# A change to a kernel

A Trainium2 kernel in raw Bass. Each change is traced through the code before it is run; then its result is given, and at the end why.

## The inputs

From the reference program:

~~~python
kernel_name = 'mk_prb_d4_jaxref_r8_0833a0'
~~~

The reference program's inputs, by name, type and shape:

~~~text
L0_attn_X: float32 [8, 256, 256]
L0_attn_Wq: float32 [256, 256]
L0_attn_bq: float32 [256]
L0_attn_Wk: float32 [256, 256]
L0_attn_bk: float32 [256]
L0_attn_Wv: float32 [256, 256]
L0_attn_bv: float32 [256]
L0_attn_Wo: float32 [256, 256]
L0_attn_bo: float32 [256]
L0_ffn_Wg: float32 [16, 256]
L0_ffn_W1: float32 [16, 176, 256]
L0_ffn_W3: float32 [16, 176, 256]
L0_ffn_W2: float32 [16, 256, 176]
L0_ffn_Ws1: float32 [352, 256]
L0_ffn_Ws3: float32 [352, 256]
L0_ffn_Ws2: float32 [256, 352]
L1_attn_Wq: float32 [256, 2048]
L1_attn_Wk: float32 [256, 512]
L1_attn_Wv: float32 [256, 512]
L1_attn_Wo: float32 [2048, 256]
L1_ffn_w_gate_up: float32 [2048, 256]
L1_ffn_w_down: float32 [256, 1024]
L2_attn_Wq: float32 [256, 256]
L2_attn_Wk: float32 [256, 256]
L2_attn_Wv: float32 [256, 256]
L2_attn_Wo: float32 [256, 256]
L2_attn_norm_w: float32 [256]
L2_ffn_norm_w: float32 [256]
L2_ffn_gate_w: float32 [32, 256]
L2_ffn_w13: float32 [32, 256, 256]
L2_ffn_w2: float32 [32, 128, 256]
L2_ffn_shared_gate_w: float32 [256, 128]
L2_ffn_shared_up_w: float32 [256, 128]
L2_ffn_shared_down_w: float32 [128, 256]
L3_attn_Wq: float32 [256, 256]
L3_attn_bq: float32 [256]
L3_attn_Wk: float32 [256, 256]
L3_attn_bk: float32 [256]
L3_attn_Wv: float32 [256, 256]
L3_attn_bv: float32 [256]
L3_attn_Wo: float32 [256, 256]
L3_attn_bo: float32 [256]
L3_ffn_router_w: float32 [64, 256]
L3_ffn_router_bias: float32 [64]
L3_ffn_gate_w: float32 [64, 64, 256]
L3_ffn_up_w: float32 [64, 64, 256]
L3_ffn_down_w: float32 [64, 256, 64]
L3_ffn_sh_gate_w: float32 [2, 256, 256]
L3_ffn_sh_up_w: float32 [2, 256, 256]
L3_ffn_sh_down_w: float32 [2, 256, 256]
~~~

## The kernel

This version passes the check below. Parts that the changes do not touch are left out, as marked.

~~~python
from contextlib import ExitStack
import numpy as np
import concourse.bass as bass
from concourse import mybir
STAGES = "0a,0f,1a,1f,2a,2f,3a,3f".split(",")
ALU = mybir.AluOpType
ACT = mybir.ActivationFunctionType
F32 = mybir.dt.float32
BF16 = mybir.dt.bfloat16
F32R = mybir.dt.float32r
I32 = mybir.dt.int32
AX_X = mybir.AxisListType.X
P = 128
D = 256
KD = D // P
SEQ = 256
NB = 8
TOK = NB * SEQ
NT = TOK // P
QT = SEQ // P
# ... lines 21 to 23 left out
SMALL = ("wq", "wk", "wv", "wo", "bq", "bk", "bv", "bo")
CONSTS = ("ident", "cmask", "cmask01", "before", "ones")
class Chain:
    def __init__(self, eng, sem, base=0):
        self.eng, self.sem, self.base, self.count = eng, sem, base, 0
# ... lines 29 to 32 left out
class Space:
    def __init__(self, nc, ctx, name):
        self.nc, self.ctx, self.name = nc, ctx, name
        self.sems = []
        ctx.callback(self.close)
    def sb(self, name, shape, dtype=F32):
        return self.ctx.enter_context(self.nc.sbuf_tensor(f"{self.name}_{name}", shape, dtype))
    def ps(self, name, shape, dtype=F32):
        return self.ctx.enter_context(self.nc.psum_tensor(f"{self.name}_{name}", shape, dtype))
    def sem(self, name):
        self.sems.append(self.nc.alloc_semaphore(name=f"{self.name}_{name}"))
        return self.sems[-1]
    def close(self):
# ... lines 46 to 55 stand in the diff
    with nc.Block() as block:
        @block.gpsimd
        def _(pool):
            nc.gpsimd.memset(zeros[:, :], 0.0).then_inc(zeroed, 1)
        @block.sync
        def _(sync):
# ... lines 62 to 67 stand in the diff
            for at in range(0, rows.shape[1], step):
                sync.dma_start(rows[:, at:at + step], zeros[:, :]).then_inc(cleared, 16)
def store(nc, out, const):
    with ExitStack() as ctx:
        store_all(nc, Space(nc, ctx, "store"), out, const)
# ... lines 73 to 79 left out
def normalize(nc, name, src, const, xn, xT, eps, rms, w_dram=None, add_src=False):
    with ExitStack() as ctx:
        sp = Space(nc, ctx, name)
# ... lines 83 to 97 left out
        w_in = sp.sem("w_in")
        chain = sp.sem("chain")
        ident = const["ident"]
        with nc.Block() as block:
# ... lines 102 to 144 left out
            def _(act):
                act.wait_ge(chain, 1)
                act.wait_ge(var_ready, 1)
                nc.scalar.activation(std[:, :], tmp[:, :], ACT.Sqrt, bias=epsb[:, 0:1]).then_inc(std_ready, 1)
                if w_dram is not None:
                    act.wait_ge(w_in, 16)
                for t in range(NT):
                    act.wait_ge(turned, t + 1)
                    if w_dram is None:
                        nc.scalar.activation(xT[:, :, t * P:(t + 1) * P], pT[t % 2][:, :, :],
                                             ACT.Copy).then_inc(copied, 1)
                    else:
                        for k in range(KD):
                            last = nc.scalar.activation(xT[:, k, t * P:(t + 1) * P], pT[t % 2][:, k, :],
                                                        ACT.Copy, scale=wcol[:, k:k + 1])
                        last.then_inc(copied, 1)
OOB = 65536.0
THR = 16
def dispatch_row(nc, xn, xg, n_rows, slot_d, t, j, dispatched):
    nc.gpsimd.indirect_dma_start(out=xg[:, :], out_offset=bass.IndirectOffsetOnAxis(ap=slot_d[:, t, j:j + 1], axis=0),
# ... lines 165 to 171 stand in the diff
        sp = Space(nc, ctx, name)
        w = sp.sb("w", [P, KD, E])
        bias = sp.sb("bias", [P, E])
# ... lines 175 to 204 left out
        w_in = sp.sem("w_in")
# ... lines 206 to 216 left out
        if blocks:
            passed = sp.sb("passed", [1, blocks[1], E])
            owner = sp.sb("owner", [1, blocks[1]])
        n_in = 4 + (bias_dram is not None)
        with nc.Block() as block:
            @block.sync
            def _(sync):
                sync.dma_start(w[:, :, :], w_dram).then_inc(w_in, 16)
                sync.dma_start(order[:, :], const["order_dram"][:, 0:E]).then_inc(w_in, 16)
                sync.dma_start(count_up[:, :], const["count_up_dram"]).then_inc(w_in, 16)
# ... lines 227 to 232 stand in the diff
            def _(pe):
                pe.wait_ge(w_in, 16 * n_in)
                for t in range(NT):
                    for k in range(KD):
                        last = nc.tensor.matmul(plog[t // per][:, t % per, :], xT[:, k, t * P:(t + 1) * P], w[:, k, :],
# ... lines 238 to 241 left out
                    nc.tensor.matmul(prank[i][:, :, :], const["before"][:, :], sel[:, i * per:(i + 1) * per, :],
                                     start=True, stop=True)
# ... lines 244 to 251 left out
            def _(dve):
# ... lines 253 to 266 left out
                def eight_best(to, of):
                    for t in range(NT):
                        nc.vector.max(to[:, t, :], of[:, t, :]).then_inc(chain, 1)
# ... lines 270 to 382 left out
def block_experts(nc, name, const, xn, wres, w_loaded, I, table, work, xg, y, slot, wt, K, wcol_dram=None,
                  y_out=None, rows_in=None):
    XR, YR, GR = 4, 4, 8
    parts = [(0, P)] if I == P else [(0, P), (P, I)]
# ... lines 387 to 393 left out
    with ExitStack() as ctx:
        sp = Space(nc, ctx, name)
# ... lines 396 to 423 left out
        def after(eng, sem, value):
            if value > 0:
                eng.wait_ge(sem, value)
        with nc.Block() as block:
# ... lines 428 to 455 left out
            def _(pe):
# ... lines 457 to 465 left out
                def turn_x(n):
                    after(pe, xT_ready, n - 1)
                    if work[n][0] == "routed":
                        r = turn[n]
                        pe.wait_ge(x_in[r % XR], 16 * (r // XR + 1))
                        rows = xs[r % XR][:, :]
                    else:
                        rows = xn[:, work[n][1], :]
# ... lines 474 to 513 left out
            def _(act):
                def copy_x(n):
# ... lines 516 to 519 left out
                    else:
                        for k in range(KD):
                            last = nc.scalar.activation(xgT[n % 2][:, k, :], pX[n % 2][:, k, :], ACT.Copy,
                                                        scale=wcol[:, k:k + 1])
# ... lines 524 to 581 left out
def gated_ffn(nc, name, const, xT, bank, n_pieces, cT=None, extra=None, combine=None):
# ... lines 583 to 588 left out
    with ExitStack() as ctx:
        sp = Space(nc, ctx, name)
# ... lines 591 to 613 left out
        w_in = [sp.sem(f"w_in{i}") for i in range(2)]
# ... lines 615 to 634 left out
        odd = n_pieces % 2
# ... lines 636 to 651 left out
        with nc.Block() as block:
            @block.sync
            def _(sync):
                def load(p, buf):
                    sync.dma_start(w[buf][:, :], bank[bass.ds(p, 1), :, :].rearrange("a p w -> p (a w)")
                                   ).then_inc(w_in[buf], 16)
                for half in range(2):
                    done = half * n_pieces
                    for buf in range(2):
                        if half:
                            sync.wait_ge(w_used, done - 1 + buf + (odd if buf == 0 else 0))
                        load(buf, buf)
                    if n_pieces // 2 > 1:
                        with sync.Fori(1, n_pieces // 2) as i:
                            for buf in range(2):
                                sync.wait_ge(w_used, 2 * i + (done + buf - 1))
                                load(2 * i + buf, buf)
                    if odd:
                        sync.wait_ge(w_used, done + n_pieces - 2)
                        load(n_pieces - 1, 0)
            @block.tensor
            def _(pe):
                def piece(half, p, buf, turn):
# ... lines 675 to 679 left out
                    def product(to, col, at, width):
                        parts = [(wp, xp, k) for k in range(KD) for wp, xp in ((wh, xh), (wh, xl), (wl, xh))]
# ... lines 682 to 758 left out
            if cT is not None:
                @block.gpsimd
                def _(pool):
                    def piece(half, p, buf, turn):
                        pool.wait_ge(w_in[buf], turn * 16 + 16 * (half * per_buf[buf] + 1))
                        pool.wait_ge(c_done, p * G + G * (half * n_pieces + 1 + (half and buf == 0 and odd)))
# ... lines 765 to 798 left out
            def _(dve):
# ... lines 800 to 830 left out
                for half in range(2):
                    def piece(p, buf, turn, more):
                        n = p + half * n_pieces
                        for g, (at, width) in enumerate(groups(half)):
# ... lines 835 to 840 left out
                            to = prod if cT is not None else hid[g]
# ... lines 842 to 864 left out
CAP = 32
# ... lines 866 to 869 left out
def slot_experts(nc, name, const, a, bank, xg, y, y_out, rows_in):
    NW, XR, YR = 4, 4, 4
    WB = KD * 2 * P + D
    S2 = 2 * CAP
    with ExitStack() as ctx:
        sp = Space(nc, ctx, name)
# ... lines 876 to 886 left out
        py = [sp.ps(f"py{i}", [P, 512]) for i in range(2)]
        pair_in = sp.sem("pair_in")
        w_in = [sp.sem(f"w_in{i}") for i in range(NW)]
# ... lines 890 to 901 left out
        def after(eng, sem, value):
            if value > 0:
                eng.wait_ge(sem, value)
        def cols(buf):
            return buf[:, 0:2 * S2].rearrange("p (j s) -> p j s", j=2)
        with nc.Block() as block:
# ... lines 908 to 926 left out
            def _(pe):
# ... lines 928 to 933 left out
                def hidden(q):
# ... lines 935 to 937 left out
                    for bank_of, at, done in ((pg, 0, g_done), (pu, P, u_done)):
# ... lines 939 to 944 left out
                        last.then_inc(done, 1)
# ... lines 946 to 997 left out
HS = 16
DH = D // HS
# ... lines 1000 to 1006 stand in the diff
    LEAD = 24
    ST = 3 * DH
# ... lines 1009 to 1018 stand in the diff
        v = sp.sb("v", [P, QT * KD, HC * VS])
        s = sp.sb("s", [P, RING, SC])
# ... lines 1021 to 1024 left out
        oT = [sp.sb(f"oT{i}", [P, KD, SEQ]) for i in range(2)]
        ring = [sp.ps(f"ring{i}", [P, 512]) for i in range(2)]
        ppT = [sp.ps(f"ppT{i}", [P, 512]) for i in range(2)]
# ... lines 1028 to 1041 stand in the diff
        s_done = sp.sem("s_done")
        max_ready = sp.sem("max_ready")
        exp_ready = sp.sem("exp_ready")
# ... lines 1045 to 1049 left out
        pv_done = sp.sem("pv_done")
        o_ready = sp.sem("o_ready")
        out_done = sp.sem("out_done")
# ... lines 1053 to 1065 stand in the diff
        SLOTS_ALL = range(-LEAD, NH + 4)
# ... lines 1067 to 1101 stand in the diff
                            sync.dma_start(to, of).then_inc(loaded, 16)
                    load(2 * c + 1, 0)
                    if c + 1 < NC:
# ... lines 1105 to 1113 stand in the diff
                    pool.wait_ge(inv_ready, H + 1)
                    for t, lo_, hi_ in spans:
                        rows = s[:, H % RING, lo_:hi_]
                        last = nc.gpsimd.tensor_tensor(rows, rows, rinv[:, H % RING, t:t + 1].broadcast_to([P, hi_ - lo_]),
                                                       ALU.mult)
                    last.then_inc(scaled, 1)
                    if H % 2:
                        send(H // 2)
            @block.tensor
            def _(pe):
# ... lines 1124 to 1135 stand in the diff
                    after(pe, hi_ready, sent["pieces"])
# ... lines 1137 to 1142 stand in the diff
                                                    wts["wv"][:, k, c * P:(c + 1) * P], start=(k == 0), stop=(k == KD - 1))
                    last.then_inc(v_done, 1)
                def scores(H):
# ... lines 1146 to 1157 stand in the diff
                        last = nc.tensor.transpose(ppT[H % 2][:, i * P:(i + 1) * P], s[:, H % RING, i * P:(i + 1) * P],
                                                   ident[:, :])
                    last.then_inc(turned, 1)
                def values(H):
                    b, h = divmod(H, HS)
                    c, j = divmod(h, HC)
                    pe.wait_ge(odd_copied if H % 2 else even_copied, H // 2 + 1)
                    if j == 0:
                        pe.wait_ge(v_ready, KD * b + c + 1)
                        after(pe, o_ready, b - 1)
                    first, final = j == 0, j == HC - 1
                    nc.tensor.matmul(pv[b % 2][:, c, :], v[:, c, j * P:(j + 1) * P], pT[H % 2][:, 0:SEQ],
                                     start=first, stop=final, skip_group_check=True)
                    last = nc.tensor.matmul(pv[b % 2][:, c, P:SEQ], v[:, KD + c, j * P:(j + 1) * P],
                                            pT[H % 2][:, SEQ:SC], start=False, stop=final, skip_group_check=True)
# ... lines 1173 to 1178 stand in the diff
                        for k in range(KD):
# ... lines 1180 to 1186 stand in the diff
                    i = piece_at(slot)
                    if i is not None:
                        piece(i)
                    if 0 <= slot < NH:
                        turn(slot)
                    for c in range(KD):
                        b = batch_at(slot - HC * c, 6)
                        if b is not None:
                            project_values(b, c)
                    b = batch_at(slot - HS - 2, 0)
                    if b is not None:
                        output(b)
                    if 0 <= slot - 1 < NH:
                        values(slot - 1)
            @block.scalar
            def _(act):
# ... lines 1203 to 1211 stand in the diff
                    j = H % RING
                    for t, lo_, hi_ in spans:
                        last = nc.scalar.activation(s[:, j, lo_:hi_], s[:, j, lo_:hi_], ACT.Exp, scale=-1.0,
                                                    bias=nmax[:, j, t:t + 1], accum_out=rsum[:, j, t:t + 1])
                    last.then_inc(exp_ready, 1)
                def copy_p(H):
                    act.wait_ge(turned, H + 1)
                    nc.scalar.activation(pT[0][:, :], ppT[0][:, 0:SC], ACT.Copy).then_inc(even_copied, 1)
                def copy_o(b):
# ... lines 1221 to 1227 stand in the diff
                    i = piece_at(slot)
                    if i is not None:
                        round_piece(i)
                    if 0 <= slot < NH and slot % 2 == 0:
                        copy_p(slot)
                    b = batch_at(slot - HS, 0)
                    if b is not None:
                        copy_o(b)
            @block.vector
            def _(dve):
# ... lines 1238 to 1245 stand in the diff
                    after(dve, pv_done, KD * (b - 1) + c + 1)
                    to = v[:, :, :].rearrange("p (t k) (j s) -> p t k j s", t=QT, j=HC)[:, :, c, :, 0:DH]
                    nc.vector.tensor_tensor(to, pj[:, 0:QT * P].rearrange("p (t j d) -> p t j d", t=QT, d=DH),
                                            bvb[:, c * P:(c + 1) * P].rearrange("p (j d) -> p j d", d=DH).unsqueeze(1)
                                            .broadcast_to([P, QT, HC, DH]), ALU.add).then_inc(v_ready, 1)
                def maxima(H):
# ... lines 1252 to 1254 left out
                    for t, lo_, hi_ in spans:
                        last = nc.vector.tensor_tensor_reduce(s[:, j, lo_:hi_], ring[H % 2][:, lo_:hi_],
                                                              const["cmask"][:, lo_:hi_], op0=ALU.add, scale=-scale,
# ... lines 1258 to 1262 left out
                def copy_p(H):
                    dve.wait_ge(turned, H + 1)
                    nc.vector.tensor_copy(pT[1][:, :], ppT[1][:, 0:SC]).then_inc(odd_copied, 1)
                def add_out(b):
                    dve.wait_ge(out_done, b + 1)
                    dve.wait_ge(bo_added, 1)
# ... lines 1269 to 1275 stand in the diff
                        inverse(slot + 2)
                    if 0 <= slot + 4 < NH:
                        maxima(slot + 4)
# ... lines 1279 to 1283 left out
                    for c in range(KD):
                        b = batch_at(slot - HC * c, 6)
                        if b is not None:
                            copy_values(b, c)
                    b = batch_at(slot - HS - 3, 0)
                    if b is not None:
                        add_out(b)
HL = 2
EL = D // HL
def linear_attention(nc, name, const, xT, w, o, resident, send):
    with ExitStack() as ctx:
        sp = Space(nc, ctx, name)
        wts = {n: sp.sb(n, [P, KD, D]) for n in ("wq", "wk", "wv")}
        cm = sp.sb("cm", [P, SC])
        xb = sp.sb("xb", [P, KD, SEQ])
        v = sp.sb("v", [P, QT, D])
        q = sp.sb("q", [P, HL, SEQ])
        k = sp.sb("k", [P, HL, SEQ])
        f = sp.sb("f", [P, HL, SEQ])
        a = sp.sb("a", [P, HL, SEQ])
# ... lines 1304 to 1315 left out
        w_in = sp.sem("w_in")
# ... lines 1317 to 1320 left out
        v_ready = sp.sem("v_ready")
# ... lines 1322 to 1331 left out
        tiles = [(h, t) for h in range(HL) for t in range(QT)]
        with nc.Block() as block:
            @block.sync
            def _(sync):
                for n in ("wq", "wk", "wv"):
                    sync.dma_start(wts[n][:, :, :], w[n]).then_inc(w_in, 16)
                sync.dma_start(cm[:, :], const["cmask01T_dram"]).then_inc(w_in, 16)
                for to, of, loaded in resident:
                    sync.dma_start(to, of).then_inc(loaded, 16)
            @block.gpsimd
            def _(pool):
                for b in range(NB):
                    pool.wait_ge(v_done, b + 1)
                    nc.gpsimd.tensor_copy(xb[:, :, :], xT[:, :, b * SEQ:(b + 1) * SEQ]).then_inc(xb_ready, 1)
# ... lines 1346 to 1348 left out
            def _(pe):
                def project_batch(b, first=False):
# ... lines 1351 to 1353 left out
                    for to, n, done in ((pk, "wk", k_done), (pq, "wq", q_done)):
# ... lines 1355 to 1360 left out
                        last.then_inc(done, 1)
                    if not first:
                        pe.wait_ge(v_ready, b)
                    for t in range(QT):
                        for c in range(KD):
                            last = nc.tensor.matmul(pv[:, t, :], xb[:, c, t * P:(t + 1) * P], wts["wv"][:, c, :],
                                                    start=(c == 0), stop=(c == KD - 1))
                    last.then_inc(v_done, 1)
                def attend(b):
# ... lines 1370 to 1376 left out
                    pe.wait_ge(v_ready, b + 1)
# ... lines 1378 to 1394 left out
            def _(act):
                with act.Fori(0, NB) as b:
# ... lines 1397 to 1407 left out
                    nc.scalar.activation(v[:, :, :], pv[:, :, :], ACT.Copy).then_inc(v_ready, 1)
                    act.wait_ge(chain, b * NCHAIN + 6)
                    for h, t in tiles:
                        nc.scalar.activation(up[:, h, t * P:(t + 1) * P], a[:, h, t * P:(t + 1) * P], ACT.Exp,
                                             bias=nmid[:, h, t:t + 1])
                        last = nc.scalar.activation(down[:, h, t * P:(t + 1) * P], a[:, h, t * P:(t + 1) * P], ACT.Exp,
                                                    bias=a[:, h, t * P + P // 2 - 1:t * P + P // 2], scale=-1.0)
# ... lines 1415 to 1452 left out
def project(nc, name, const, xT, w_dram):
    with ExitStack() as ctx:
        sp = Space(nc, ctx, name)
        w = sp.sb("w", [P, KD, D])
        po = [sp.ps(f"po{i}", [P, 2, D]) for i in range(4)]
        w_in = sp.sem("w_in")
        done = sp.sem("done")
        added = sp.sem("added")
        with nc.Block() as block:
# ... lines 1462 to 1465 left out
            def _(pe):
                pe.wait_ge(w_in, 16)
                for i in range(NT // 2):
# ... lines 1469 to 1474 left out
                    last.then_inc(done, 1)
            @block.vector
            def _(dve):
                for i in range(NT // 2):
                    dve.wait_ge(done, i + 1)
                    nc.vector.tensor_tensor(const["x"][:, 2 * i:2 * i + 2, :], const["x"][:, 2 * i:2 * i + 2, :],
                                            po[i % 4][:, :, :], ALU.add).then_inc(added, 1)
HQ = 16
HKV = 4
GQ = HQ // HKV
HB = GQ + 1
EH = 128
NBLK = 2 * HB * QT
NTT = NBLK // 4
def attention_mixed(nc, name, const, xT, w):
    scale = float(EH) ** -0.5
# ... lines 1491 to 1493 left out
    with ExitStack() as ctx:
        sp = Space(nc, ctx, name)
        wq = sp.sb("wq", [P, KD, HKV, GQ * EH])
        wk = sp.sb("wk", [P, KD, HKV * EH])
        wv = sp.sb("wv", [P, KD, HKV * EH])
        wo = sp.sb("wo", [P, HQ, D])
# ... lines 1500 to 1530 left out
        ppT = sp.ps("ppT", [P, 512])
        pout = sp.ps("pout", [P, QT, D])
        w_in = sp.sem("w_in")
# ... lines 1534 to 1539 left out
        v_ready = sp.sem("v_ready")
# ... lines 1541 to 1567 left out
        def after(eng, sem, value):
            if value > 0:
                eng.wait_ge(sem, value)
# ... lines 1571 to 1577 left out
        with nc.Block() as block:
            @block.sync
            def _(sync):
                sync.dma_start(wk[:, :, :], w["wk"]).then_inc(w_in, 16)
                sync.dma_start(wv[:, :, :], w["wv"]).then_inc(w_in, 16)
                sync.dma_start(wq[:, :, :, :], w["wq"]).then_inc(w_in, 16)
                for to, n in ((cos, "cos"), (sin, "sin"), (decay, "decay"), (wo, "wo")):
                    sync.dma_start(to[:, :, :], w[n]).then_inc(w_in, 16)
# ... lines 1586 to 1605 left out
            def _(pe):
                sent = {"keys": 0, "decays": 0, "values": 0}
# ... lines 1608 to 1642 left out
                def turn(n, m):
# ... lines 1644 to 1651 left out
                    for c in range(4):
                        blk = 4 * m + c
                        kind, h, t = blk // (HB * QT), blk // QT % HB, blk % QT
                        last = nc.tensor.transpose(pt[:, c * P:(c + 1) * P], src[:, kind, t, h, :], ident[:, :])
                    last.then_inc(tt_done, 1)
                def scores(H):
# ... lines 1658 to 1660 left out
                    of = tt[n % 2]
                    for kind, bank, read, done in ((0, pS, max_ready, s_done), (1, pG, g_read, g_done)):
                        after(pe, read, H)
                        nc.tensor.matmul(bank[:, 0:P], of[:, kind, h, 0, :], of[:, kind, GQ, 0, :], start=True, stop=True)
                        nc.tensor.matmul(bank[:, P:SC], of[:, kind, h, 1, :], of[:, kind, GQ, :, :],
                                         start=True, stop=True).then_inc(done, 1)
# ... lines 1667 to 1672 left out
                def values(H):
                    of = v[H // GQ % 4]
                    pe.wait_ge(pT_read, H + 1)
                    pe.wait_ge(v_ready, H // GQ + 1)
# ... lines 1677 to 1723 left out
            def _(act):
                def split(bank):
                    return bank[:, :].rearrange("p (h e) -> p h e", e=EH)
                def gates(b, t):
# ... lines 1728 to 1732 left out
                    if t == QT - 1:
                        act.wait_ge(k_read, QT * (b + 1))
                        nc.scalar.activation(gate[:, :, :, :], gate[:, :, :, :], ACT.Ln, bias=1.0).then_inc(gate_ready, 1)
                def decay_exps(b, t):
# ... lines 1737 to 1740 left out
                    nc.scalar.activation(down[b % 2][:, t, :, :], split(pkd), ACT.Exp, scale=-1.0).then_inc(decay_ready, 1)
# ... lines 1742 to 1759 left out
                def copy_values(n):
                    act.wait_ge(v_done, n + 1)
                    after(act, oT_done, GQ * (n - 3))
                    nc.scalar.activation(v[n % 4][:, :, :], pv, ACT.Copy).then_inc(v_ready, 1)
# ... lines 1764 to 1768 left out
                def exps(H):
                    act.wait_ge(max_ready, H + 1)
                    j = H % GQ
                    for t, (lo, hi) in enumerate(spans):
                        last = nc.scalar.activation(s[j][:, lo:hi], s[j][:, lo:hi], ACT.Exp, scale=-1.0,
                                                    bias=nmax[j][:, t:t + 1], accum_out=rsum[j][:, t:t + 1])
                    last.then_inc(exp_ready, 1)
                def copy_p(H):
                    act.wait_ge(pT_done, H + 1)
                    after(act, oT_done, H - 1)
                    nc.scalar.activation(pT[H % 2][:, :], ppT[:, 0:SC], ACT.Copy).then_inc(pT_read, 1)
                def copy_o(H):
                    act.wait_ge(oT_done, H + 1)
                    nc.scalar.activation(oT[H % 2][:, :], po[:, :], ACT.Copy, scale=0.5).then_inc(oT_read, 1)
# ... lines 1783 to 1887 left out
def program(nc, a, out):
    with ExitStack() as ctx:
        sp = Space(nc, ctx, "all")
        const = {"x": sp.sb("x", [P, NT, D])}
# ... lines 1892 to 1895 left out
        const["order_dram"] = a["order"]
        const["count_up_dram"] = a["count_up"]
        const["blocks_of_dram"] = a["blocks_of"]
# ... lines 1899 to 1905 stand in the diff
                    kept.sem("dispatched"), [kept.sem(f"y_out{i}") for i in range(4)])
        def sender(n_rows, slot_d, dispatched):
            return lambda i: dispatch_row(nc, xn, xg, n_rows, slot_d, i // 4, i % 4, dispatched)
        ALL_SENT = 16 * NT * 4
        with ExitStack() as layer:
            E, I, NBLK = 16, 176, 80
            kept = Space(nc, layer, "l0")
# ... lines 1913 to 1931 stand in the diff
                              wt, 4, y_out=y_out, rows_in=(dispatched, ALL_SENT))
            gated_ffn(nc, "f0", const, xT, a["L0_shared"], 3,
                      combine=(y[0:NBLK * P, :], slot, wt, 4, [(sem, 16 * NBLK // 4) for sem in y_out]))
        if "1a" in STAGES or "1f" in STAGES:
            normalize(nc, "n1", const["x"], const, xn, xT, 1e-5, False)
        if "1a" in STAGES:
            attention_mixed(nc, "a1", const, xT, {k: a["L1_" + k] for k in ("wq", "wk", "wv", "wo", "cos", "sin", "decay")})
        if "1f" in STAGES:
            gated_ffn(nc, "f1", const, xT, a["L1_bank"], 8)
        if "2a" in STAGES or "2f" in STAGES:
            normalize(nc, "n2", const["x"], const, xn, xT, 1e-5, False)
        with ExitStack() as layer:
            E, NBLK = 32, 96
            kept = Space(nc, layer, "l2")
            table = kept.sb("table", [1, NBLK], I32)
            slot_d, slot, wt, dispatched, y_out = slots(kept)
            w_loaded = kept.sem("w_loaded")
            o = kept.sb("o", [P, NT, D])
            fT = o[:, :, :].rearrange("p t d -> p (t d)").rearrange("p (k c) -> p k c", k=KD)
            normalize(nc, "n2f", xn, const, xn, fT, 1e-6, True, a["L2_ffn_norm"], add_src=True)
            route_slots(nc, "r2", const, fT, a["L2_gate"], E, 4, slot_d, slot, wt, cap=2 * TOK * 4 // E,
                        blocks=(table, NBLK))
            wres = kept.sb("wres", [P, E + 1, 6 * P])
            resident = [(wres[:, e:e + 11, :], a["L2_resident"][:, e:e + 11, :], w_loaded) for e in range(0, E + 1, 11)]
            linear_attention(nc, "a2", const, xT, {k: a["L2_" + k] for k in ("wq", "wk", "wv")}, o, resident,
                             sender(NBLK * P, slot_d, dispatched))
            normalize(nc, "n2o", o, const, o, xT, 1e-6, True, a["L2_attn_norm"])
            project(nc, "p2", const, xT, a["L2_wo"])
            work = [("shared", t, E) for t in range(NT // 2)] + [("routed", b) for b in range(NBLK)] + \
                [("shared", t, E) for t in range(NT // 2, NT)]
            block_experts(nc, "e2", const, xn, wres, [(w_loaded, 16 * len(resident))], P, table, work, xg, y, slot, wt, 4,
                          a["L2_ffn_norm"], rows_in=(dispatched, ALL_SENT))
        if "3a" in STAGES or "3f" in STAGES:
            normalize(nc, "n3", const["x"], const, xn, xT, 1e-5, False)
# ... lines 1966 to 1974 stand in the diff
                      combine=(y[0:NSLOT, :], slot, wt, 4, [(sem, 16 * SCH // 4) for sem in y_out]))
        store(nc, out, const)
def host_layout(inp):
    f = {k: np.asarray(v) for k, v in inp.items()}
    a = {"X": f["L0_attn_X"]}
    def bank(w1, w3, w2, expert_of):
        rows = w1.shape[0]
        n = -(-rows // P)
        E = int(expert_of.max()) + 1
        b = np.zeros((n, P, KD * 2 * P + D + P), np.float32)
        for p in range(n):
            r = slice(p * P, min((p + 1) * P, rows))
# ... lines 1987 to 1991 left out
            for part in range(PARTS if E > 1 else 0):
                b[p, :, KD * 2 * P + D:][part * E + expert_of[r], np.arange(m)] = 1.0
# ... lines 1994 to 1996 left out
    a["L1_bank"] = bank(gu[:n], gu[n:], f["L1_ffn_w_down"].T, np.zeros(n, np.int64))
# ... lines 1998 to 2001 left out
    for l in ("L0_", "L3_"):
# ... lines 2003 to 2010 left out
    E, I = f["L0_ffn_W1"].shape[:2]
    sh = f["L0_ffn_Ws1"].shape[0]
    a["L0_shared"] = bank(f["L0_ffn_Ws1"], f["L0_ffn_Ws3"], f["L0_ffn_Ws2"].T, np.zeros(sh, np.int64))
    def rows(w):
# ... lines 2015 to 2024 left out
    E, I = f["L2_ffn_w2"].shape[:2]
    w13 = f["L2_ffn_w13"].transpose(0, 2, 1)
    def resident(w1, w3, w2):
        n, I = w1.shape[:2]
        gu = np.concatenate([w1.transpose(0, 2, 1), w3.transpose(0, 2, 1)], 2)
        gu = gu.reshape(n, KD, P, 2 * I).transpose(2, 0, 1, 3).reshape(P, n, KD * 2 * I)
        parts = -(-I // P)
# ... lines 2032 to 2041 left out
    E, I = f["L3_ffn_gate_w"].shape[:2]
# ... lines 2043 to 2077 left out
~~~

## The check

Each version is built for the chip and then run in the instruction-level simulator with its race detector on. The run must end, and the outputs must be finite and agree with the reference within bounds. A version can fail by a data race, a semaphore race, a deadlock, NaN or inf, wrong values, a read of memory that it has not written, or a refusal by the build. The simulator fills memory that was never written with NaN and refuses most reads of bytes that still belong to an earlier tile.

## Change 1, to the kernel above

~~~diff
--- before.py
+++ after.py
@@ -46,10 +46,10 @@
         if self.sems:
             self.nc.clear_and_free_semaphores(self.sems)
             self.nc.all_engine_barrier()
-def setup(nc, x_dram, const, blank):
+def setup(nc, x_dram, const, blank, prefetch):
     with ExitStack() as ctx:
-        load_all(nc, Space(nc, ctx, "setup"), x_dram, const, blank)
-def load_all(nc, sp, x_dram, const, blank):
+        load_all(nc, Space(nc, ctx, "setup"), x_dram, const, blank, prefetch)
+def load_all(nc, sp, x_dram, const, blank, prefetch):
     loaded = sp.sem("loaded")
     zeroed = sp.sem("zeroed")
     rows, zeros, cleared = blank
@@ -62,6 +62,8 @@
             sync.dma_start(const["x"][:, :, :], x_dram.rearrange("b (s p) d -> p (b s) d", p=P)).then_inc(loaded, 16)
             for name in CONSTS:
                 sync.dma_start(const[name][:, :], const[name + "_dram"]).then_inc(loaded, 16)
+            for to, of, done in prefetch:
+                sync.dma_start(to, of).then_inc(done, 16)
             sync.wait_ge(loaded, 16 * (1 + len(CONSTS)))
             sync.wait_ge(zeroed, 1)
             step = zeros.shape[1]
@@ -165,7 +167,7 @@
                                  in_=xn[:, t, :], in_offset=None, bounds_check=n_rows - 1,
                                  oob_is_err=False).then_inc(dispatched, 16)
 def route_slots(nc, name, const, xT, w_dram, E, K, slot_d, slot, wt, groups=None, bias_dram=None,
-                renorm=True, cap=None, fixed=None, blocks=None, cleared=None):
+                renorm=True, cap=None, fixed=None, blocks=None, cleared=None, prefetch=()):
     per = min(NT, 512 // E)
     banks = NT // per
     with ExitStack() as ctx:
@@ -227,6 +229,8 @@
                 sync.dma_start(blocks_of[:, :], const["blocks_of_dram"]).then_inc(w_in, 16)
                 if bias_dram is not None:
                     sync.dma_start(bias[:, :], bias_dram[0, :].partition_broadcast(P)).then_inc(w_in, 16)
+                for to, of, loaded in prefetch:
+                    sync.dma_start(to, of).then_inc(loaded, 16)
                 if cleared:
                     sync.wait_ge(*cleared)
             @block.tensor
@@ -1000,7 +1004,23 @@
 HC = P // DH
 SC = P + SEQ
 VS = P + DH
-def attention_small(nc, name, const, xT, w, scale, qk_rows, send, resident=()):
+def small_weights(kept, w):
+    tiles = {n: kept.sb(n, [P, KD, D]) for n in ("wq", "wk", "wv", "wo")}
+    tiles |= {n: kept.sb(n, [P, KD]) for n in ("bq", "bk")}
+    tiles |= {n: kept.sb(n, [P, D]) for n in ("bv", "bo")}
+    loads = []
+    for loaded, names in ((kept.sem("qk_in"), ("wq", "bq", "wk", "bk")), (kept.sem("v_in"), ("wv", "bv")),
+                          (kept.sem("o_in"), ("wo", "bo"))):
+        for n in names:
+            if n in ("bv", "bo"):
+                loads.append((tiles[n][:, :], w[n][0, :].partition_broadcast(P), loaded))
+            elif n in ("bq", "bk"):
+                loads.append((tiles[n][:, :], w[n], loaded))
+            else:
+                loads.append((tiles[n][:, :, :], w[n], loaded))
+        tiles[names[0] + "_in"] = (loaded, 16 * len(names))
+    return tiles, loads
+def attention_small(nc, name, const, xT, wts, scale, qk_rows, send, resident=()):
     NH = NB * HS
     CHUNK = 2 * SEQ
     NC = TOK // CHUNK
@@ -1009,10 +1029,8 @@
     RING = 8
     with ExitStack() as ctx:
         sp = Space(nc, ctx, name)
-        wts = {n: sp.sb(n, [P, KD, D]) for n in ("wq", "wk", "wv", "wo")}
-        bias = [sp.sb(f"bias{i}", [P, KD]) for i in range(2)]
-        bvb = sp.sb("bvb", [P, D])
-        bob = sp.sb("bob", [P, D])
+        bias = [wts["bq"], wts["bk"]]
+        bvb, bob = wts["bv"], wts["bo"]
         hi = [sp.sb(f"hi{i}", [P, CHUNK], F32R) for i in range(2)]
         lo = [sp.sb(f"lo{i}", [P, CHUNK], F32R) for i in range(2)]
         stack = [[sp.sb(f"{n}s{i}", [P, HC // 2, SEQ], F32R) for i in range(2)] for n in "qk"]
@@ -1028,14 +1046,13 @@
         pv = [sp.ps(f"pv{i}", [P, KD, SEQ]) for i in range(2)]
         pj = sp.ps("pj", [P, 512])
         pend = sp.ps("pend", [P, QT, D])
-        w_in = sp.sem("w_in")
         v_zeroed = sp.sem("v_zeroed")
         bo_added = sp.sem("bo_added")
         piece_done = sp.sem("piece_done")
         hi_ready = sp.sem("hi_ready")
         lo_ready = sp.sem("lo_ready")
-        hi_out = [sp.sem(f"hi_out{i}") for i in range(2)]
-        lo_out = [sp.sem(f"lo_out{i}") for i in range(2)]
+        hi_out = [sp.sem(f"hi_out{i}") for i in range(4)]
+        lo_out = [sp.sem(f"lo_out{i}") for i in range(4)]
         stacked = [sp.sem(f"stacked{i}") for i in range(2)]
         v_done = sp.sem("v_done")
         v_ready = sp.sem("v_ready")
@@ -1053,13 +1070,16 @@
         added = sp.sem("added")
         ident = const["ident"]
         spans = ((0, 0, P), (1, P, SC))
-        PIECES = [(c, n, k) for c in range(NC) for n in range(2) for k in range(KD)]
+        first_banks = [ppT[0][:, :], ppT[1][:, :], pend[:, :, :].rearrange("p t d -> p (t d)")]
+        PIECES = [(c, n, k) for c in range(NC) for k in range(KD) for n in range(2)]
         def after(eng, sem, value):
             if value > 0:
                 eng.wait_ge(sem, value)
         def piece_at(slot):
             c, left = divmod(slot + LEAD, 2 * HS)
             return 4 * c + left // 3 if left % 3 == 0 and left < 12 and 0 <= c < NC else None
+        def piece_bank(i):
+            return first_banks[i] if i < len(first_banks) else pj[:, :]
         def batch_at(slot, ahead):
             b, left = divmod(slot + ahead, HS)
             return b if left == 0 and 0 <= b < NB else None
@@ -1067,35 +1087,32 @@
         with nc.Block() as block:
             @block.sync
             def _(sync):
-                for n in ("wq", "wk", "wv", "wo"):
-                    sync.dma_start(wts[n][:, :, :], w[n]).then_inc(w_in, 16)
-                for to, n in ((bias[0], "bq"), (bias[1], "bk")):
-                    sync.dma_start(to[:, :], w[n]).then_inc(w_in, 16)
-                for to, n in ((bvb, "bv"), (bob, "bo")):
-                    sync.dma_start(to[:, :], w[n][0, :].partition_broadcast(P)).then_inc(w_in, 16)
                 def store(i):
                     c, n, k = PIECES[i]
-                    for part, ready, tiles, out in ((0, hi_ready, hi, hi_out), (1, lo_ready, lo, lo_out)):
+                    heads = slice(HC * k, HC * (k + 1))
+                    for ready, tiles, out, parts in ((hi_ready, hi, hi_out, ((0, 2), (0, 1))[n]),
+                                                     (lo_ready, lo, lo_out, ((1,), (2,))[n])):
                         sync.wait_ge(ready, i + 1)
-                        sync.dma_start(qk_rows[n, part, k * P:(k + 1) * P, c * CHUNK:(c + 1) * CHUNK],
-                                       tiles[i % 2][:, :].bitcast(F32)).then_inc(out[i % 2], 16)
+                        for part in parts:
+                            sync.dma_start(qk_rows[n, heads, part, :, c * CHUNK:(c + 1) * CHUNK],
+                                           tiles[i % 2][:, :].bitcast(F32)).then_inc(out[i % 4], 16)
                 def load(b, half):
                     c = b // 2
-                    for i in range(2):
-                        sync.wait_ge(hi_out[i], 16 * 2 * (c + 1))
-                        sync.wait_ge(lo_out[i], 16 * 2 * (c + 1))
+                    for i in (2 * half, 2 * half + 1):
+                        sync.wait_ge(hi_out[i], 32 * (c + 1))
+                        sync.wait_ge(lo_out[i], 16 * (c + 1))
                     after(sync, s_done, HS * b + HC * (half - 1))
-                    for n, parts in ((0, (0, 1, 0)), (1, (0, 0, 1))):
+                    for n in range(2):
                         for odd in range(2):
-                            for j, part in enumerate(parts):
-                                rows = qk_rows[n, part, half * P:(half + 1) * P, b * SEQ:(b + 1) * SEQ].rearrange(
-                                    "(a o d) t -> o d a t", o=2, d=DH)[odd]
-                                at = 64 * odd + DH * j
-                                sync.dma_start(stack[n][half][at:at + DH, :, :].bitcast(F32), rows).then_inc(stacked[half], 16)
-                for i in range(4):
-                    store(i)
+                            rows = qk_rows[n, HC * half + odd:HC * (half + 1):2, :, :, b * SEQ:(b + 1) * SEQ]
+                            sync.dma_start(stack[n][half][64 * odd:64 * odd + ST, :, :].bitcast(F32),
+                                           rows.rearrange("a j d t -> (j d) a t")).then_inc(stacked[half], 16)
+                store(0)
+                store(1)
+                load(0, 0)
+                store(2)
+                store(3)
                 for c in range(NC):
-                    load(2 * c, 0)
                     load(2 * c, 1)
                     if c == 0:
                         for to, of, loaded in resident:
@@ -1105,9 +1122,11 @@
                         for i in range(4 * c + 4, 4 * c + 8):
                             store(i)
                     load(2 * c + 1, 1)
+                    if c + 1 < NC:
+                        load(2 * c + 2, 0)
             @block.gpsimd
             def _(pool):
-                pool.wait_ge(w_in, 16 * 8)
+                pool.wait_ge(*wts["wo_in"])
                 nc.gpsimd.tensor_tensor(const["x"][:, :, :], const["x"][:, :, :],
                                         bob[:, :].unsqueeze(1).broadcast_to([P, NT, D]), ALU.add).then_inc(bo_added, 1)
                 for H in range(NH):
@@ -1124,12 +1143,13 @@
                 sent = {"pieces": 0, "values": 0}
                 def piece(i):
                     c, n, k_out = PIECES[i]
-                    after(pe, hi_ready, i)
-                    after(pe, lo_ready, i)
-                    after(pe, v_ready, sent["values"])
+                    if i > len(first_banks):
+                        after(pe, hi_ready, i)
+                        after(pe, lo_ready, i)
+                        after(pe, v_ready, sent["values"])
                     sent["pieces"] = i + 1
                     for k in range(KD):
-                        last = nc.tensor.matmul(pj[:, :], wts[("wq", "wk")[n]][:, k, k_out * P:(k_out + 1) * P],
+                        last = nc.tensor.matmul(piece_bank(i), wts[("wq", "wk")[n]][:, k, k_out * P:(k_out + 1) * P],
                                                 xT[:, k, c * CHUNK:(c + 1) * CHUNK], start=(k == 0), stop=(k == KD - 1))
                     last.then_inc(piece_done, 1)
                 def project_values(b, c):
@@ -1137,6 +1157,8 @@
                     after(pe, lo_ready, sent["pieces"])
                     after(pe, v_ready, KD * b + c)
                     sent["values"] = KD * b + c + 1
+                    if b == 0 and c == 0:
+                        pe.wait_ge(*wts["wv_in"])
                     for t in range(QT):
                         for k in range(KD):
                             last = nc.tensor.matmul(pj[:, t * P:(t + 1) * P], xT[:, k, b * SEQ + t * P:b * SEQ + (t + 1) * P],
@@ -1146,12 +1168,15 @@
                     b, h = divmod(H, HS)
                     half, a, r = h // HC, h % HC // 2, 64 * (h % 2)
                     if h % HC == 0:
-                        pe.wait_ge(stacked[half], 16 * 12 * (b + 1))
+                        pe.wait_ge(stacked[half], 16 * 4 * (b + 1))
                     after(pe, max_ready, H - 1)
                     q, k = (stack[n][half][r:r + ST, a, :] for n in range(2))
                     nc.tensor.matmul(ring[H % 2][:, 0:P], q[:, 0:P], k[:, 0:P], start=True, stop=True)
                     nc.tensor.matmul(ring[H % 2][:, P:SC], q[:, P:SEQ], k[:, :], start=True, stop=True).then_inc(s_done, 1)
                 def turn(H):
+                    if H == 0:
+                        pe.wait_ge(hi_ready, len(first_banks))
+                        pe.wait_ge(lo_ready, len(first_banks))
                     pe.wait_ge(scaled, H + 1)
                     after(pe, odd_copied if H % 2 else even_copied, H // 2)
                     for i in range(3):
@@ -1173,6 +1198,8 @@
                     if final:
                         last.then_inc(pv_done, 1)
                 def output(b):
+                    if b == 0:
+                        pe.wait_ge(*wts["wo_in"])
                     pe.wait_ge(o_ready, b + 1)
                     after(pe, added, b)
                     for t in range(QT):
@@ -1180,7 +1207,7 @@
                             last = nc.tensor.matmul(pend[:, t, :], oT[b % 2][:, k, t * P:(t + 1) * P], wts["wo"][:, k, :],
                                                     start=(k == 0), stop=(k == KD - 1))
                     last.then_inc(out_done, 1)
-                pe.wait_ge(w_in, 16 * 8)
+                pe.wait_ge(*wts["wq_in"])
                 for slot in SLOTS_ALL:
                     if 0 <= slot + 4 < NH:
                         scores(slot + 4)
@@ -1203,9 +1230,9 @@
                 def round_piece(i):
                     n, k = PIECES[i][1:]
                     act.wait_ge(piece_done, i + 1)
-                    after(act, hi_out[i % 2], 16 * (i // 2))
+                    after(act, hi_out[(i - 2) % 4], 32 * ((i + 2) // 4))
                     after(act, lo_ready, i - 1)
-                    nc.scalar.activation(hi[i % 2][:, :], pj[:, :], ACT.Identity,
+                    nc.scalar.activation(hi[i % 2][:, :], piece_bank(i), ACT.Identity,
                                          bias=bias[n][:, k:k + 1]).then_inc(hi_ready, 1)
                 def exps(H):
                     act.wait_ge(max_ready, H + 1)
@@ -1221,7 +1248,7 @@
                     act.wait_ge(pv_done, KD * (b + 1))
                     after(act, out_done, b - 1)
                     nc.scalar.activation(oT[b % 2][:, :, :], pv[b % 2][:, :, :], ACT.Copy).then_inc(o_ready, 1)
-                act.wait_ge(w_in, 16 * 8)
+                act.wait_ge(*wts["wq_in"])
                 for slot in SLOTS_ALL:
                     if 0 <= slot + 3 < NH:
                         exps(slot + 3)
@@ -1238,8 +1265,8 @@
                 def rest_piece(i):
                     n, k = PIECES[i][1:]
                     dve.wait_ge(hi_ready, i + 1)
-                    after(dve, lo_out[i % 2], 16 * (i // 2))
-                    nc.vector.scalar_tensor_tensor(out=lo[i % 2][:, :], in0=pj[:, :], scalar=bias[n][:, k:k + 1],
+                    after(dve, lo_out[(i - 2) % 4], 16 * ((i + 2) // 4))
+                    nc.vector.scalar_tensor_tensor(out=lo[i % 2][:, :], in0=piece_bank(i), scalar=bias[n][:, k:k + 1],
                                                    in1=hi[i % 2][:, :], op0=ALU.add, op1=ALU.subtract).then_inc(lo_ready, 1)
                 def copy_values(b, c):
                     dve.wait_ge(v_done, KD * b + c + 1)
@@ -1269,7 +1296,8 @@
                     nc.vector.tensor_tensor(const["x"][:, 2 * b:2 * b + QT, :], const["x"][:, 2 * b:2 * b + QT, :],
                                             pend[:, :, :], ALU.add).then_inc(added, 1)
                 nc.vector.memset(v[:, :, :], 0.0).then_inc(v_zeroed, 1)
-                dve.wait_ge(w_in, 16 * 8)
+                dve.wait_ge(*wts["wq_in"])
+                dve.wait_ge(*wts["wv_in"])
                 dve.wait_ge(v_zeroed, 1)
                 for slot in SLOTS_ALL:
                     if 0 <= slot + 2 < NH:
@@ -1899,7 +1927,7 @@
         xn = sp.sb("xn", [P, NT, D])
         xT = sp.sb("xT", [P, KD, TOK])
         xg = nc.dram_tensor("xg", (96 * P, D), F32, kind="Internal").ap()
-        qk_rows = nc.dram_tensor("qk_rows", (2, 2, D, TOK), F32, kind="Internal").ap()
+        qk_rows = nc.dram_tensor("qk_rows", (2, HS, 3, DH, TOK), F32, kind="Internal").ap()
         y = nc.dram_tensor("y", (96 * P, D), F32, kind="Internal").ap()
         def slots(kept):
             return (kept.sb("slot_d", [P, NT, 4], I32), kept.sb("slot", [P, NT, 4], I32), kept.sb("wt", [P, NT, 4]),
@@ -1913,19 +1941,20 @@
             slot_d, slot, wt, dispatched, y_out = slots(kept)
             table = kept.sb("table", [1, NBLK], I32)
             w_loaded = kept.sem("w_loaded")
+            wts, w_loads = small_weights(kept, {k: a["L0_" + k] for k in SMALL})
             with ExitStack() as first:
                 sp0 = Space(nc, first, "blank")
                 zeros = sp0.sb("zeros", [P, 6144])
                 cleared = sp0.sem("cleared")
                 rows = xg.rearrange("(p r) d -> p (r d)", p=P)
-                setup(nc, a["X"], const, (rows, zeros, cleared))
+                setup(nc, a["X"], const, (rows, zeros, cleared), w_loads)
                 normalize(nc, "n0", const["x"], const, xn, xT, 1e-5, False)
                 route_slots(nc, "r0", const, xT, a["L0_Wg"], E, 4, slot_d, slot, wt, groups=(4, 2), renorm=False,
                             blocks=(table, NBLK), cleared=(cleared, 16 * (rows.shape[1] // zeros.shape[1])))
             with ExitStack() as experts:
                 wres = Space(nc, experts, "l0e").sb("wres", [P, E, 2 * KD * I + 2 * D])
                 resident = [(wres[:, e:e + 4, :], a["L0_resident"][:, e:e + 4, :], w_loaded) for e in range(0, E, 4)]
-                attention_small(nc, "a0", const, xT, {k: a["L0_" + k] for k in SMALL}, 0.25, qk_rows,
+                attention_small(nc, "a0", const, xT, wts, 0.25, qk_rows,
                                 sender(NBLK * P, slot_d, dispatched), resident)
                 work = [("routed", b) for b in range(NBLK)]
                 block_experts(nc, "e0", const, xn, wres, [(w_loaded, 16 * len(resident))], I, table, work, xg, y, slot,
@@ -1966,9 +1995,10 @@
         with ExitStack() as layer:
             kept = Space(nc, layer, "l3")
             slot_d, slot, wt, dispatched, y_out = slots(kept)
+            wts, w_loads = small_weights(kept, {k: a["L3_" + k] for k in SMALL})
             route_slots(nc, "r3", const, xT, a["L3_router"], SEX, 4, slot_d, slot, wt, bias_dram=a["L3_router_bias"],
-                        cap=CAP, fixed=CAP)
-            attention_small(nc, "a3", const, xT, {k: a["L3_" + k] for k in SMALL}, 0.25, qk_rows,
+                        cap=CAP, fixed=CAP, prefetch=w_loads)
+            attention_small(nc, "a3", const, xT, wts, 0.25, qk_rows,
                             sender(NSLOT, slot_d, dispatched))
             slot_experts(nc, "s3", const, a, a["L3_bank"], xg, y, y_out, rows_in=(dispatched, ALL_SENT))
             gated_ffn(nc, "f3", const, xT, a["L3_shared"], 4,
~~~

### Trace

1. Hunks in order.
- `setup`/`load_all`: new `prefetch` list, issued on sync after the constants.
- `route_slots`: new `prefetch=()`, issued after the `w_in` loads.
- `small_weights`: eight tiles and three semaphores (`qk_in`, `v_in`, `o_in`) in the layer's space.
- `attention_small`: weights arrive as `wts`; `w_in` goes; `hi_out` and `lo_out` grow from 2 to 4; `PIECES` becomes (c, k, n); pieces 0, 1, 2 use `ppT[0]`, `ppT[1]`, `pend`.
- Sync queue: `store` writes head-major rows with duplicate hi parts; `load` makes 4 DMAs; `load(0, 0)` goes ahead of `store(2)`.
- PE, ACT, DVE and Pool waits are rewritten.
- `qk_rows` is (2, 16, 3, 16, 2048); both callers pass loads.

2. Are the prefetched bytes complete before each reader? The key is `names[0] + "_in"`, giving `wq_in` (4 loads, 64), `wv_in` (2, 32), `wo_in` (2, 32). Each load increments by 16, and each wait asks for the full total.
- PE reads wq and wk after `wq_in`, wv after `wv_in` at batch 0, c 0, and wo after `wo_in` in `output(0)`.
- ACT reads bq and bk after `wq_in`.
- DVE reads bq, bk and bv after `wq_in` and `wv_in`.
- Pool reads bo after `wo_in`.
Every reader of the removed `w_in` has a replacement on its own engine.

3. Can these semaphores be cleared early, or the tiles overlaid? They live in `kept`, opened before `first`, so `zeros` and `wres` are allocated beside them. `load_all` clears only its own space. In layer 3 `small_weights(kept, ...)` precedes `route_slots`, and `kept` closes after `gated_ffn`. All three totals are waited on long before that close.

4. Does the piece order agree with the indices? i = 4c + 2k + n, so i % 4 = 2k + n and i % 2 = n. In `store`, q hi goes to parts 0 and 2 with lo at 1; k hi to 0 and 1 with lo at 2. The old loads used (0, 1, 0) and (0, 0, 1), so the stacked layout is the same: hi, lo, hi against hi, hi, lo. `heads` is 8k to 8k+8, and a row within the slice is head*16 + d, matching output row order 128k + 16*head + d.

5. Store shapes: destination [8, 16, 512], source [128, 512], both 65,536 elements walked in the same order. The two forms differ in rank. The Trainium skill states no equal-rank rule for a copy, and the source takes partitions from dim 0 only. No printed line settles what the builder asks; this remains a residual risk. The load side: heads 8*half+odd with step 2 gives 4, `rows` is [4, 3, 16, 256], and j and d merge (j step 16*2048, d step 2048), giving [48, 4, 256]. The destination is rows 64*odd to 64*odd+48, ST = 48, last row 111. Shapes equal.

6. Store semaphores. Each piece adds 32 to `hi_out[i % 4]` and 16 to `lo_out[i % 4]`. `round_piece(i)` waits on `hi_out[(i - 2) % 4]` for `32 * ((i + 2) // 4)`. At i=0 and 1 the value is zero. At i=2: index 0, 32, so piece 0's two stores. At i=6: index 0, 64, piece 4. At i=15: index 1, 128, piece 13, the fourth on that index. So the tile's previous user has fully landed. `lo_out` is the same with 16. DVE's read of `hi` is still covered by `lo_ready, i - 1`.

7. Does `load(b, half)` wait for the right pieces? Indices 2*half and 2*half+1 are k = half with n = 0, 1: heads 8*half to 8*half+7. Thresholds are 32(c+1) and 16(c+1). For `load(0, 0)` that is pieces 0 and 1, already issued. Could pieces of the next chunk meet an old threshold early? `load(2c + 1, 1)` follows stores 4c+4 to 4c+7, but the same queue already passed the same thresholds in `load(2c, 1)`. No ambiguity remains.

8. `stacked[half]`: 2 n times 2 odd is 4 DMAs, 64 per load; PE waits 64(b+1). A load for b+1 first waits `s_done` at 16(b+1) + 8(half-1): 8 for b=1, half 0, which is the end of batch 0's first half. So PE has passed the earlier wait, and the stack tile is free.

9. Can sync's order hang? Sequence: stores 0, 1; load(0,0); stores 2, 3; then load(0,1), load(1,0), stores 4 to 7, load(1,1), load(2,0). Piece slots are -24, -21, -18, -15, then 8, 11, 14, 17. Load(0,0) needs only stores 0 and 1. Piece 2's rounding needs store 0, already issued. Load(1,0) needs `s_done` 8, from scores issued by slot 3. Store 7 needs piece 7 at slot 17, before which PE issues scores up to 21, needing load(1,0) only. Scores(24), at slot 20, needs load(1,1), which follows store 7. In later chunks load(2c+2, 0) merely stands at the end of trip c instead of the head of the next; the last trip omits it. No cycle.

10. PSUM of the first pieces. Pieces 0, 1, 2 have separate 2 KiB banks; piece 3 is the first user of `pj`, so `i > len(first_banks)` omitting waits for i=3 is sound: project_values starts at slot -6. Piece 4 at slot 8 waits `hi_ready` 4, `lo_ready` 4 and `v_ready` 2, covering `pj`'s readers. Before slot -6's projection PE waits both counters for 4. So `turn(0)`, whose own waits are 3, and `turn(1)` find `ppT` read out, and `output(0)` at slot 18 finds `pend` read. ACT and DVE read a bank in turn through `hi_ready`. The flattened `pend` is 2*256 = 512 contiguous words, and each group starts with `start=(k == 0)`.

11. Bank reads by ACT and DVE while PE writes: piece 1 is written to `ppT[1]` while ACT reads `ppT[0]`; the banks differ, so the PSUM page's collision rule is not met.

12. Space: the weights, 8 KiB + 2 KiB + 16 bytes a partition, now also live through experts and FFN. In attention nothing grows. In `block_experts`, x, xn and xT take 48 KiB and `wres` 76 KiB, about 134 KiB with the weights; the omitted tiles prevent a total, but ample room is visible.

13. Weighing: every moved wait has a count that agrees, and no ordering fault was found. The riskiest new access is the early `load(0, 0)` of `qk_rows`, closed by `sync.wait_ge(hi_out[i], 32 * (c + 1))` with its `lo_out` companion. What remains open is the unequal rank of the store and the unseen space total, neither of which a printed line turns into a failure. The forecast is that it passes.

Verdict before the run: it passes the check (chance of passing: 82 in 100).

### Result

The version passed the check.

## Why change 1 passed

A near version failed with a semaphore race:

~~~text
SemaphoreRace: Activation (I-3040) waits for semaphore $114 a0_hi_out0 >= 16, which can be met by SP (I-545) (incremented it to 16) and also by SP (I-546) (incremented it to 32): on hardware the wait may pass after either.
~~~

From that version to this one:

~~~diff
--- before.py
+++ after.py
@@ -1052,6 +1052,6 @@
         hi_ready = sp.sem("hi_ready")
         lo_ready = sp.sem("lo_ready")
-        hi_out = [sp.sem(f"hi_out{i}") for i in range(2)]
-        lo_out = [sp.sem(f"lo_out{i}") for i in range(2)]
+        hi_out = [sp.sem(f"hi_out{i}") for i in range(4)]
+        lo_out = [sp.sem(f"lo_out{i}") for i in range(4)]
         stacked = [sp.sem(f"stacked{i}") for i in range(2)]
         v_done = sp.sem("v_done")
@@ -1096,10 +1096,10 @@
                         for part in parts:
                             sync.dma_start(qk_rows[n, heads, part, :, c * CHUNK:(c + 1) * CHUNK],
-                                           tiles[i % 2][:, :].bitcast(F32)).then_inc(out[i % 2], 16)
+                                           tiles[i % 2][:, :].bitcast(F32)).then_inc(out[i % 4], 16)
                 def load(b, half):
                     c = b // 2
-                    for i in range(2):
-                        sync.wait_ge(hi_out[i], 16 * 2 * (2 * c + half + 1))
-                        sync.wait_ge(lo_out[i], 16 * (2 * c + half + 1))
+                    for i in (2 * half, 2 * half + 1):
+                        sync.wait_ge(hi_out[i], 32 * (c + 1))
+                        sync.wait_ge(lo_out[i], 16 * (c + 1))
                     after(sync, s_done, HS * b + HC * (half - 1))
                     for n in range(2):
@@ -1231,5 +1231,5 @@
                     n, k = PIECES[i][1:]
                     act.wait_ge(piece_done, i + 1)
-                    after(act, hi_out[i % 2], 16 * (i // 2))
+                    after(act, hi_out[(i - 2) % 4], 32 * ((i + 2) // 4))
                     after(act, lo_ready, i - 1)
                     nc.scalar.activation(hi[i % 2][:, :], piece_bank(i), ACT.Identity,
@@ -1266,5 +1266,5 @@
                     n, k = PIECES[i][1:]
                     dve.wait_ge(hi_ready, i + 1)
-                    after(dve, lo_out[i % 2], 16 * (i // 2))
+                    after(dve, lo_out[(i - 2) % 4], 16 * ((i + 2) // 4))
                     nc.vector.scalar_tensor_tensor(out=lo[i % 2][:, :], in0=piece_bank(i), scalar=bias[n][:, k:k + 1],
                                                    in1=hi[i % 2][:, :], op0=ALU.add, op1=ALU.subtract).then_inc(lo_ready, 1)
~~~

The weakest place is reuse of a `hi` tile. Each hi piece is now stored twice (`for part in parts`), so the tile is free only after both DMAs have landed.

The near version kept `after(act, hi_out[i % 2], 16 * (i // 2))`. At i=2 that asks `hi_out[0]` for 16, while piece 0's two stores raise it to 32. The message names exactly this: a0_hi_out0 >= 16, which SP I-545 (to 16) and SP I-546 (to 32) can each meet. ACT could then overwrite `hi[0]` while one store still reads it. By the Trainium skill's DMA page, two DMAs in flight on one semaphore leave an intermediate value saying nothing of which bytes landed.

This version waits `32 * ((i + 2) // 4)` on `hi_out[(i - 2) % 4]`: 32 on index 0 at i=2, 64 on index 0 at i=6, 128 on index 1 at i=15. Each equals all increments up to and including piece i-2, so only the full total meets it. The rule comes from that page and the message. The original kernel kept 16 safely because it made one hi store per piece. Two semaphores with the threshold raised to 32 were not run.

On a chip. No chip run of this version is shown, and a pass in the simulator leaves that open.

The trace in hindsight. The forecast was right. Step 6 decided it: 32 per piece on `hi_out[i % 4]`, with waits of 32 at i=2, 64 at i=6 and 128 at i=15, all confirmed on recount. Step 8's 16(b+1) + 8(half-1) is right for a load of batch b+1, because the code waits HS * b + HC * (half - 1) with the load's own b. Only its example changes the meaning of b: the 8 for "b=1, half 0" is right with b as the load's own batch, which is b=0 in the formula. The pass settles for the build step 5's doubt about a rank-3 destination with a rank-2 source, and step 12's partial space sum, which rested on tiles left out.

To carry over. When a tile that was stored by one DMA is stored by two on the same semaphore, recount every wait that frees the tile, so that its threshold is the sum of all increments.
